# A change to a kernel

A Trainium2 kernel in Tile for eight cores. Each change is traced through the code before it is run; then its result is given, and at the end why.

## The inputs

From the reference program:

~~~python
kernel_name = 'mk_vit_tower_d1_tok_img768_r4_a7be16'
~~~

The reference program's inputs, by name, type and shape, before any split over the cores:

~~~text
x: bfloat16 [64, 3, 224, 224]
L0_tok_ln1_g: bfloat16 [768]
L0_tok_ln1_b: bfloat16 [768]
L0_tok_W: bfloat16 [768, 192]
L0_tok_b: bfloat16 [192]
L0_tok_ln2_g: bfloat16 [192]
L0_tok_ln2_b: bfloat16 [192]
L0_attn_w_qkv: bfloat16 [576, 192]
L0_attn_b_qkv: bfloat16 [576]
L0_attn_w_proj: bfloat16 [192, 192]
L0_attn_b_proj: bfloat16 [192]
L0_ffn_ln1_g: bfloat16 [192]
L0_ffn_ln1_b: bfloat16 [192]
L0_ffn_in_w: bfloat16 [576, 192]
L0_ffn_in_b: bfloat16 [576]
L0_ffn_out_w: bfloat16 [192, 192]
L0_ffn_out_b: bfloat16 [192]
L0_ffn_mlp_w1: bfloat16 [192, 768]
L0_ffn_mlp_b1: bfloat16 [768]
L0_ffn_mlp_w2: bfloat16 [768, 192]
L0_ffn_mlp_b2: bfloat16 [192]
L0_ffn_ln2_g: bfloat16 [192]
L0_ffn_ln2_b: bfloat16 [192]
L0_ffn_gate_w: bfloat16 [4, 192]
L0_ffn_gate_b: bfloat16 [4]
L0_ffn_exp_w1: bfloat16 [4, 192, 768]
L0_ffn_exp_b1: bfloat16 [4, 768]
L0_ffn_exp_w2: bfloat16 [4, 768, 192]
L0_ffn_exp_b2: bfloat16 [4, 192]
~~~

## The kernel

This version passes the check below.

~~~python
from itertools import chain
from concourse import mybir
from concourse.masks import make_identity
F32 = mybir.dt.float32
BF = mybir.dt.bfloat16
ALU = mybir.AluOpType
ACTF = mybir.ActivationFunctionType
NG = 2
NT = 7
P = 112
D = 192
GC = NT * P
EPS = 1e-5
LO, HI = 1e-30, 1e30
CHUNKS = ((0, 4), (4, 3))
def input_shard_spec():
    return {"x": (("core_a", "core_b", "hbm"), None, None, None)}
class Kern:
    def __init__(self, tc, ins, outs):
        self.tc, self.nc, self.ins, self.out = tc, tc.nc, ins, outs[0]
    def tile(self, shape, dt, name):
        return self.const.tile(shape, dt, name=name)
    def padded(self, shape, name, ones=False, eng=None):
        t = self.tile(shape, BF, name)
        flat = t[96:128].rearrange("p a b c -> p (a b c)" if len(shape) == 4 else "p a b -> p (a b)" if len(shape) == 3 else "p a b c d -> p (a b c d)")
        (eng or self.nc.vector).memset(flat.bitcast(F32), 0.0)
        if ones:
            flat = t[96:97, 1].rearrange("p a b -> p (a b)") if len(shape) == 4 else t[96:97, 1]
            (eng or self.nc.vector).memset(flat.bitcast(mybir.dt.uint32), 0x3F803F80)
        return t
    def mm(self, shape, dt, name):
        return self.pmm.tile(shape, dt, name=name, tag="mm")
    def load_x(self, g, X):
        for b in range(4):
            for wh in range(2):
                for c in range(3):
                    src = self.ins["x"][4 * g + b, c, :, wh * P:wh * P + P].rearrange("(h q) w -> h q w", q=16)
                    lo = 56 * wh + 14 * b
                    eng = self.nc.sync if g else (self.nc.sync, self.nc.scalar, self.nc.gpsimd)[c]
                    eng.dma_start(out=X[lo:lo + 14, g, c], in_=src)
    def row_bcast(self, name, n=P):
        t = self.tile([n, D], BF, name=f"bc_{name}")
        self.nc.gpsimd.dma_start(out=t[:], in_=self.ins[name][None, :].to_broadcast([n, D]))
        return t
    def setup_a(self):
        nc, ins = self.nc, self.ins
        self.wtg = self.hp.tile([128, 2, 6, D], BF, name="wtg", tag="hT")
        wt = self.wtg[:, 0]
        nc.scalar.dma_start(out=wt.rearrange("r (ph c) e -> r ph c e", ph=2),
                            in_=ins["L0_tok_W"][:, :].rearrange("(ph r c) e -> r ph c e", ph=2, c=3))
        self.g1 = self.tile([128, 6], BF, "g1")
        self.b1 = self.tile([128, 6], BF, "b1")
        for t, n in ((self.g1, "L0_tok_ln1_g"), (self.b1, "L0_tok_ln1_b")):
            nc.scalar.dma_start(out=t[:].rearrange("r (ph c) -> r ph c", ph=2),
                                in_=ins[n][:].rearrange("(ph r c) -> r ph c", ph=2, c=3))
        self.ident = self.tile([128, 128], BF, "ident")
        make_identity(nc, self.ident[:])
        self.ones = self.tile([128, 128], BF, "ones")
        nc.vector.memset(self.ones[:], 1.0)
        self.mhalf = self.tile([P, NT], F32, "mhalf")
        nc.vector.memset(self.mhalf[:], -0.5)
        self.eps = self.tile([P, 1], F32, "eps")
        nc.vector.memset(self.eps[:], EPS)
        junk = self.tile([P, 1], F32, "junk")
        nc.scalar.activation(out=junk[:], in_=self.eps[:], func=ACTF.Sqrt)
    def setup(self):
        nc, ins = self.nc, self.ins
        wt, wg, g1, b1 = self.wtg[:, 0], self.wtg[:, 1], self.g1, self.b1
        nc.vector.tensor_tensor(out=wg, in0=wt, in1=g1[:].unsqueeze(2).to_broadcast([128, 6, D]), op=ALU.mult)
        b1bc = self.work.tile([128, 6, P], BF, name="b1bc", tag="xk")
        nc.vector.tensor_copy(out=b1bc[:], in_=b1[:].unsqueeze(2).to_broadcast([128, 6, P]))
        ps = self.mm([128, 2, D], F32, "ps_c")
        for i in range(6):
            nc.tensor.matmul(ps[:, 0, :], lhsT=self.ones[:], rhs=wg[:, i, :], start=i == 0, stop=i == 5)
        for i in range(6):
            nc.tensor.matmul(ps[:P, 1, :], lhsT=b1bc[:, i, :], rhs=wt[:, i, :], start=i == 0, stop=i == 5)
        cs = self.tmp.tile([128, D], F32, name="cs")
        nc.scalar.mul(cs[:], ps[:, 0, :], 1.0 / 768)
        self.wc = self.tile([128, 6, D + 1], BF, "wc")
        nc.vector.tensor_tensor(out=self.wc[:, :, 0:D], in0=wg, in1=cs[:].unsqueeze(1).to_broadcast([128, 6, D]), op=ALU.subtract)
        nc.vector.memset(self.wc[:, :, D:D + 1], 1.0)
        tb = self.row_bcast("L0_tok_b")
        self.cbc = self.tile([P, D], F32, "cbc")
        nc.vector.tensor_tensor(out=self.cbc[:], in0=ps[:P, 1, :], in1=tb[:], op=ALU.add)
        self.g2 = self.row_bcast("L0_tok_ln2_g")
        self.b2 = self.row_bcast("L0_tok_ln2_b")
        self.turn = 0
        self.wqk = [self.padded([128, 2, 2, 12, 16], f"wqk{l}") for l in range(2)]
        self.wv = [self.padded([128, 2, 12, 16], f"wv{l}") for l in range(2)]
        self.wpt = [self.padded([128, 2, D], f"wpt{l}") for l in range(2)]
        self.xTs = [self.padded([128, 2, GC], f"xT{i}", True, None if i < 2 else nc.gpsimd) for i in range(3)]
        self.ks = [self.padded([128, 2, GC], f"k{i}", eng=nc.gpsimd if i == 0 else None) for i in range(2)]
        for i, t in enumerate(self.ks):
            (nc.vector if i else nc.gpsimd).memset(t[96:97].rearrange("p a b -> p (a b)").bitcast(mybir.dt.uint32), 0x3F803F80)
        self.recs = self.tile([128, 2 * NG * 4, 2, 12], F32, "recs")
        self.qm = [self.xp.tile([128, 2, 6, GC], BF, name="qm0", tag="X")]
        flat = self.qm[0][:].rearrange("p a b c -> p (a b c)")
        nc.gpsimd.memset(flat[:96].bitcast(F32), 0.0)
        nc.vector.memset(flat[96:128].bitcast(mybir.dt.uint32), 0xC300C300)
        self.aTs = [self.padded([128, 2, NT * 2, 56], f"aT{i}", True, nc.gpsimd) for i in range(2)]
        self.gw = self.padded([128, 2, 4], "gw", eng=nc.gpsimd)
        self.w1 = self.padded([128, 2, 5, 768], "w1", eng=nc.gpsimd)
        self.tri = self.tile([P, NT, 4, 4], F32, "tri")
        nc.gpsimd.memset(self.tri[:], 0.0)
        for e in range(1, 4):
            nc.gpsimd.memset(self.tri[:, :, e, 0:e], 1.0)
    def setup_attn(self, l):
        nc, ins = self.nc, self.ins
        wq, bq, wp, bp = (("L0_attn_w_qkv", "L0_attn_b_qkv", "L0_attn_w_proj", "L0_attn_b_proj") if l == 1 else
                          ("L0_ffn_in_w", "L0_ffn_in_b", "L0_ffn_out_w", "L0_ffn_out_b"))
        stage = self.pp.tile([97, 2112], BF, name=f"stage{l}", tag="pt")
        nat = stage[:96, 0:1152].rearrange("r (a k) -> r a k", a=6)
        natp = stage[:96, 1152:1536].rearrange("r (a k) -> r a k", a=2)
        bt = stage[96:97, 1536:2112]
        nc.scalar.dma_start(out=nat, in_=ins[wq][:, :].rearrange("(a r) k -> r a k", r=96))
        nc.scalar.dma_start(out=natp, in_=ins[wp][:, :].rearrange("(a r) k -> r a k", r=96))
        nc.gpsimd.dma_start(out=bt, in_=ins[bq][None, :])
        wqk, wv, wpt = self.wqk[l - 1], self.wv[l - 1], self.wpt[l - 1]
        order = "k (d h) -> k h d" if l == 1 else "k (h d) -> k h d"
        for kk in range(2):
            ps = self.mm([96, 576], BF, "ps_w")
            for a in range(6):
                nc.tensor.transpose(ps[:, a * 96:(a + 1) * 96], nat[:, a, kk * 96:(kk + 1) * 96], self.ident[:96, :96])
            for s in range(3):
                src = ps[:, s * D:(s + 1) * D].rearrange(order, h=12)
                dst = wv[:96, kk] if s == 2 else wqk[:96, kk, s]
                nc.vector.tensor_copy(out=dst, in_=src)
        for s in range(3):
            src = bt[:, s * D:(s + 1) * D].rearrange(order, h=12)
            dst = wv[96:97, 1] if s == 2 else wqk[96:97, 1, s]
            nc.vector.tensor_copy(out=dst, in_=src)
        ps = self.mm([96, 2, D], BF, "ps_wp")
        for kk in range(2):
            for o in range(2):
                nc.tensor.transpose(ps[:, kk, o * 96:(o + 1) * 96], natp[:, o, kk * 96:(kk + 1) * 96], self.ident[:96, :96])
        nc.vector.tensor_copy(out=wpt[:96], in_=ps[:])
        nc.gpsimd.dma_start(out=wpt[96:97, 1, :], in_=ins[bp][None, :])
        return wqk, wv, wpt
    def setup_ffn(self):
        nc, ins = self.nc, self.ins
        w1 = self.w1
        w2 = self.tile([128, 5, 6, D], BF, "w2")
        for kk in range(2):
            nc.sync.dma_start(out=w1[:96, kk, 4, :], in_=ins["L0_ffn_mlp_w1"][kk * 96:(kk + 1) * 96, :])
            nc.sync.dma_start(out=w1[:96, kk, 0:4, :], in_=ins["L0_ffn_exp_w1"][:, kk * 96:(kk + 1) * 96, :].rearrange("e k h -> k e h"))
        nc.gpsimd.dma_start(out=w1[96:97, 1, 4, :], in_=ins["L0_ffn_mlp_b1"][None, :])
        nc.gpsimd.dma_start(out=w1[96:97, 1, 0:4, :], in_=ins["L0_ffn_exp_b1"][:, :][None, :, :])
        nc.sync.dma_start(out=w2[:, 4], in_=ins["L0_ffn_mlp_w2"][:, :].rearrange("(m r) e -> r m e", r=128))
        for e in range(4):
            nc.sync.dma_start(out=w2[:, e], in_=ins["L0_ffn_exp_w2"][e].rearrange("(m r) e -> r m e", r=128))
        self.w2 = w2
        gn = self.tile([4, D], BF, "gn")
        nc.gpsimd.dma_start(out=gn[:], in_=ins["L0_ffn_gate_w"][:, :])
        ps = self.mm([96, 2, 4], BF, "ps_g")
        for kk in range(2):
            nc.tensor.transpose(ps[:, kk, :], gn[:, kk * 96:(kk + 1) * 96], self.ident[:4, :4])
        nc.vector.tensor_copy(out=self.gw[:96], in_=ps[:])
        nc.gpsimd.dma_start(out=self.gw[96:97, 1, :], in_=ins["L0_ffn_gate_b"][None, :])
        self.eb2 = self.tile([4, D], BF, "eb2")
        nc.gpsimd.dma_start(out=self.eb2[:], in_=ins["L0_ffn_exp_b2"][:, :])
        self.mb2 = self.row_bcast("L0_ffn_mlp_b2")
        self.aff = {}
        for k in (1, 2):
            g = self.tile([96, 2, 2], BF, f"aff{k}")
            nc.gpsimd.dma_start(out=g[:, 0, :], in_=ins[f"L0_ffn_ln{k}_g"][:].rearrange("(a r) -> r a", r=96))
            nc.gpsimd.dma_start(out=g[:, 1, :], in_=ins[f"L0_ffn_ln{k}_b"][:].rearrange("(a r) -> r a", r=96))
            gf = self.tile([96, 2, 2], F32, f"afff{k}")
            nc.vector.tensor_copy(out=gf[:], in_=g[:])
            self.aff[k] = gf
    def rsqrt(self, out, var, eps, act=False):
        nc = self.nc
        if act:
            nc.scalar.activation(out=out, in_=var, func=ACTF.Sqrt, bias=self.eps[:])
            nc.vector.reciprocal(out=out, in_=out)
            return
        nc.gpsimd.tensor_scalar(out=out, in0=var, scalar1=eps, scalar2=None, op0=ALU.add)
        nc.gpsimd.tensor_tensor(out=out, in0=out, in1=self.mhalf[:, 0:out.shape[-1]], op=ALU.pow)
    def stats(self, src, t0, n, want_var=False, act=False):
        nc = self.nc
        st = self.work.tile([P, 4, 6], F32, name="st", tag="st")
        mv = self.work.tile([P, 4, 2], F32, name="mv", tag="mv", bufs=4)
        for i in range(n):
            nc.vector.bn_stats(out=st[:, i, :], in_=src[:, t0 + i, :])
            nc.vector.bn_aggr(out=mv[:, i, :], in_=st[:, i, :])
        rs = self.work.tile([P, 4], F32, name="rstd", tag="rstd", bufs=4)
        self.rsqrt(rs[:, 0:n], mv[:, 0:n, 1], EPS, act)
        return (mv[:, :, 0], rs) if not want_var else (mv[:, :, 0], rs, mv[:, :, 1])
    def apply(self, dst, d0, src, t0, n, mean, rstd, act=False):
        nc = self.nc
        if act:
            off = self.work.tile([P, 4], F32, name="off", tag="off")
            nc.vector.scalar_tensor_tensor(out=off[:, 0:n], in0=mean[:, 0:n], scalar=-1.0, in1=rstd[:, 0:n], op0=ALU.mult, op1=ALU.mult)
        for i in range(n):
            if act and i % 2:
                nc.scalar.activation(out=dst[:, d0 + i, :], in_=src[:, t0 + i, :], func=ACTF.Identity, scale=rstd[:, i:i + 1], bias=off[:, i:i + 1])
            else:
                nc.vector.tensor_scalar(out=dst[:, d0 + i, :], in0=src[:, t0 + i, :], scalar1=mean[:, i:i + 1],
                                        scalar2=rstd[:, i:i + 1], op0=ALU.subtract, op1=ALU.mult)
    def new_xT(self):
        self.turn += 1
        return self.xTs[self.turn % 3]
    def flip(self, xT, src, s0, t0, n, aff=None, img=False):
        nc = self.nc
        for kk in range(2):
            ps = self.mm([96, 4 * P], BF, "psT")
            for i in range(n):
                nc.tensor.transpose(ps[:, i * P:(i + 1) * P], src[:, s0 + i, kk * 96:(kk + 1) * 96], self.ident[:P, :P])
            dst, sp = xT[:96, kk, t0 * P:(t0 + n) * P], ps[:, 0:n * P]
            if img:
                dst = xT[:96, kk, :].rearrange("k (b u h) -> k u b h", b=4, h=14)[:, 2 * t0:2 * (t0 + n)]
                sp = sp.rearrange("k (u b h) -> k u b h", b=4, h=14)
            if aff is None:
                nc.vector.tensor_copy(out=dst, in_=sp)
            else:
                nc.vector.tensor_scalar(out=dst, in0=sp, scalar1=aff[:, 0, kk:kk + 1], scalar2=aff[:, 1, kk:kk + 1],
                                        op0=ALU.mult, op1=ALU.add)
    def tok(self, g, X, h0):
        nc = self.nc
        act = g == 0
        ssq = self.tile([P, NT], F32, f"ssq{g}")
        y = self.big.tile([P, NT, D + 1], F32, name=f"yr{g}", tag="b1")
        def pixels(t):
            xs = self.work.tile([P, 768], BF, name="xs", tag="xs", bufs=3)
            nc.vector.tensor_copy(out=xs[:].rearrange("p (a w) -> p a w", w=16),
                                  in_=X[:, g, :, :, t * 16:(t + 1) * 16].rearrange("p c q w -> p (c q) w"))
            sq = self.work.tile([P, 768], BF, name="sq", tag="sq", bufs=1)
            nc.scalar.activation(out=sq[:], in_=xs[:], func=ACTF.Square, accum_out=ssq[:, t:t + 1])
            ps = self.psS.tile([128, 6, P], BF, name="psX", tag="S")
            for ph in range(2):
                for c in range(3):
                    nc.tensor.transpose(ps[:, ph * 3 + c, :], xs[:, c * 256 + ph * 128:c * 256 + (ph + 1) * 128], self.ident[:P, :P])
            xk = self.work.tile([128, 6, P], BF, name="xk", tag="xk")
            nc.vector.tensor_copy(out=xk[:], in_=ps[:])
            py = self.mm([128, 2, 256], F32, "py")
            for i in range(6):
                nc.tensor.matmul(py[:P, 0, 0:D + 1], lhsT=xk[:, i, :], rhs=self.wc[:, i, :], start=i == 0, stop=i == 5)
            (nc.vector.tensor_copy if g else nc.scalar.copy)(out=y[:, t, :], in_=py[:P, 0, 0:D + 1])
        if not act:
            for t in range(NT):
                pixels(t)
                yield
        for t0, n in CHUNKS:
            if act:
                for t in range(t0, t0 + n):
                    pixels(t)
                    yield
            m = self.work.tile([P, NT], F32, name="m", tag="m")
            rs = self.work.tile([P, NT], F32, name="rs", tag="rs")
            sl = slice(t0, t0 + n)
            nc.vector.tensor_scalar(out=m[:, 0:n], in0=y[:, sl, D], scalar1=1.0 / 768, scalar2=None, op0=ALU.mult)
            nc.vector.tensor_tensor(out=m[:, 0:n], in0=m[:, 0:n], in1=m[:, 0:n], op=ALU.mult)
            nc.vector.scalar_tensor_tensor(out=rs[:, 0:n], in0=ssq[:, sl], scalar=1.0 / 768, in1=m[:, 0:n], op0=ALU.mult, op1=ALU.subtract)
            self.rsqrt(rs[:, 0:n], rs[:, 0:n], EPS, g == 0)
            for t in range(t0, t0 + n):
                nc.vector.scalar_tensor_tensor(out=y[:, t, 0:D], in0=y[:, t, 0:D], scalar=rs[:, t - t0:t - t0 + 1], in1=self.cbc[:], op0=ALU.mult, op1=ALU.add)
            yield
            z = self.work.tile([P, 4, D], BF, name="z", tag="z")
            mean, rs2 = self.stats(y[:, :, 0:D], t0, n, act=g == 0)
            yield
            self.apply(z, 0, y[:, :, 0:D], t0, n, mean, rs2, act)
            veng = nc.vector if act else nc.gpsimd
            bc = lambda v: v[:].unsqueeze(1).to_broadcast([P, n, D])
            veng.tensor_tensor(out=z[:, 0:n, :], in0=z[:, 0:n, :], in1=bc(self.g2), op=ALU.mult)
            veng.tensor_tensor(out=h0[:, sl, :], in0=z[:, 0:n, :], in1=bc(self.b2), op=ALU.add)
            yield
    def qkv(self, l, g, xT, W, s_):
        nc = self.nc
        wqk, wv, wpt = W
        q = self.qkp.tile([96, 2, GC], BF, name=f"q{l}{g}", tag="q")
        k = self.ks[g]
        qm = self.qm[g]
        early = l == 1 and g == 0
        v = self.qkp.tile([P, 4, 2, 12, 17], BF, name=f"v{l}{g}", tag="v")
        nc.gpsimd.memset(v[:, :, :, :, 16:17], 1.0)
        def bank(odd, shape, name):
            return self.psS.tile(shape, F32, name=name, tag="S") if early and odd else self.mm(shape, F32, name)
        def evac(odd):
            return nc.scalar.copy if early and odd else nc.vector.tensor_copy
        for m in range(2):
            for s in range(2):
                for ip in range(2):
                    ps = bank(ip, [96, 392], "psqk")
                    cols = slice(ip * 392, ip * 392 + 392)
                    for kk in range(2):
                        nc.tensor.matmul(ps[:], lhsT=wqk[:, kk, s].rearrange("k h d -> k (h d)")[:, m * 96:(m + 1) * 96],
                                         rhs=xT[:, kk, cols], start=kk == 0, stop=kk == 1)
                    evac(ip)(out=(k if s else q)[:96, m, cols], in_=ps[:])
                    yield
                if s == 0:
                    for i in range(6):
                        (nc.gpsimd if early and m == 0 and i % 2 else nc.sync).dma_start(out=qm[16 * i:16 * i + 16, m, i, :], in_=q[16 * i:16 * i + 16, m])
            for b in range(2 * m, 2 * m + 2):
                ps = bank(b % 2, [P, 2, D], "psv")
                for ch in range(2):
                    for kk in range(2):
                        lhs = xT[:, kk, b * 196 + 84 * ch:b * 196 + 84 * ch + P]
                        nc.tensor.matmul(ps[:, ch, :], lhsT=lhs, rhs=wv[:, kk].rearrange("k h d -> k (h d)"), start=kk == 0, stop=kk == 1)
                evac(b % 2)(out=v[:, b, :, :, 0:16], in_=ps[:].rearrange("p c (h d) -> p c h d", d=16))
                yield
        s_.update(k=k, qm=qm, v=v, wpt=wpt)
    def row_max(self, k, qm, b):
        nc = self.nc
        nm = self.work.tile([128, 2, 12], F32, name="nm", tag="nm", bufs=1)
        for m in range(2):
            for qc in range(2):
                for i3 in range(2):
                    S = self.psS.tile([128, 2, 512], F32, name="Sm", tag="S")
                    for j in range(3):
                        i = 3 * i3 + j
                        nc.tensor.matmul(S[:, j // 2, (j % 2) * 196:(j % 2) * 196 + 196], lhsT=qm[:96, m, i, b * 196 + 68 * qc:b * 196 + 68 * qc + 128],
                                         rhs=k[:96, m, b * 196:(b + 1) * 196], start=True, stop=True, skip_group_check=True)
                    for j in range(3):
                        nc.vector.reduce_max(out=nm[:, qc, 6 * m + 3 * i3 + j:6 * m + 3 * i3 + j + 1],
                                             in_=S[:, j // 2, (j % 2) * 196:(j % 2) * 196 + 196], axis=mybir.AxisListType.X)
        nb = self.work.tile([128, 2, 12], BF, name="nb", tag="nb", bufs=1)
        nc.vector.tensor_scalar(out=nb[:], in0=nm[:], scalar1=-1.0, scalar2=None, op0=ALU.mult)
        nt = self.work.tile([12, 196], BF, name="nt", tag="nt", bufs=1)
        for qc in range(2):
            ps = self.mm([12, 128], BF, "pnm")
            nc.tensor.transpose(ps[:], nb[:, qc, :], self.ident[:])
            nc.vector.tensor_copy(out=nt[:, 68 * qc:68 * qc + 128], in_=ps[:])
        for m in range(2):
            nc.sync.dma_start(out=qm[96:97, m, :, b * 196:(b + 1) * 196], in_=nt[6 * m:6 * m + 6, :])
    def core(self, l, g, s_, safe=False):
        nc = self.nc
        k, qm, v = s_["k"], s_["qm"], s_["v"]
        aT = self.aTs[g]
        for b in range(4):
            if safe:
                self.row_max(k, qm, b)
            po = self.ppo.tile([128, 2, 12, 17], F32, name="po", tag="po")
            for m in range(2):
                for pr in range(3):
                    S = self.psS.tile([128, 2, 512], F32, name="S", tag="S")
                    for ch in range(2):
                        nc.tensor.matmul(S[:P, ch, 0:392], lhsT=k[:, m, b * 196 + 84 * ch:b * 196 + 84 * ch + P],
                                         rhs=qm[:, m, 2 * pr:2 * pr + 2, b * 196:(b + 1) * 196], start=True, stop=True)
                    pt = self.pp.tile([P, 2, 392], BF, name="pt", tag="pt")
                    nc.scalar.activation(out=pt[:], in_=S[:P, :, 0:392], func=ACTF.Exp, scale=0.25)
                    for i in range(2):
                        h = 6 * m + 2 * pr + i
                        for qc in range(2):
                            for ch in range(2):
                                kn = 84 if ch == 0 else P
                                c0 = i * 196 + 68 * qc
                                nc.tensor.matmul(po[:, qc, h, :], lhsT=pt[:kn, ch, c0:c0 + 128], rhs=v[:kn, b, ch, h, :],
                                                 start=ch == 0, stop=ch == 1, skip_group_check=True)
                    yield
            rec = self.recs[:, (2 * l - 2 + g) * 4 + b].unsqueeze(3)
            nc.vector.reciprocal(out=rec, in_=po[:, :, :, 16:17])
            at = self.work.tile([128, 2, 12, 16], BF, name="at", tag="at")
            nc.vector.tensor_tensor(out=at[:], in0=po[:, :, :, 0:16], in1=rec.to_broadcast([128, 2, 12, 16]), op=ALU.mult)
            pt = self.mm([96, 2, 2, 128], BF, "pat")
            for kk in range(2):
                for qc in range(2):
                    nc.tensor.transpose(pt[:, kk, qc, :], at[:, qc].rearrange("p h d -> p (h d)")[:, kk * 96:(kk + 1) * 96], self.ident[:])
            for qc, (u0, u1, c0) in enumerate(((0, 9, 0), (9, 14, 58))):
                nc.vector.tensor_copy(out=aT[:96, :, u0:u1, b * 14:(b + 1) * 14],
                                      in_=pt[:, :, qc, c0:c0 + 14 * (u1 - u0)].rearrange("k a (u h) -> k a u h", h=14))
    def safe_sums(self):
        nc = self.nc
        flat = self.recs[:].rearrange("p a q h -> p (a q h)")
        ok = self.work.tile([128, 8 * NG * 24], BF, name="ok", tag="xs", bufs=3)
        okp = self.work.tile([128, 1], BF, name="okp", tag="okp", bufs=1)
        nc.vector.tensor_scalar(out=ok[:], in0=flat, scalar1=LO, scalar2=None, op0=ALU.is_gt)
        nc.vector.scalar_tensor_tensor(out=ok[:], in0=flat, scalar=HI, in1=ok[:], op0=ALU.is_lt, op1=ALU.mult)
        nc.vector.tensor_reduce(out=okp[:], in_=ok[:], axis=mybir.AxisListType.X, op=ALU.min)
        ps = self.mm([1, 1], F32, "psf")
        nc.tensor.matmul(ps[:], lhsT=okp[:], rhs=self.ones[:, 0:1], start=True, stop=True)
        n = self.work.tile([1, 1], mybir.dt.int32, name="fine", tag="fine", bufs=1)
        nc.vector.tensor_copy(out=n[:], in_=ps[:])
        return n
    def add_proj(self, g, s_, res, out):
        nc = self.nc
        aT, wpt = self.aTs[g], s_["wpt"]
        for t0 in range(0, NT, 2):
            n = min(2, NT - t0)
            ps = self.mm([P, 2, D], F32, "psp")
            for i in range(n):
                t = t0 + i
                for kk in range(2):
                    nc.tensor.matmul(ps[:, i, :], lhsT=aT[:, kk, 2 * t:2 * t + 2, :].rearrange("k u p -> k (u p)"), rhs=wpt[:, kk, :], start=kk == 0, stop=kk == 1)
            nc.vector.tensor_tensor(out=out[:, t0:t0 + n, :], in0=ps[:, 0:n, :], in1=res[:, t0:t0 + n, :], op=ALU.add)
            yield
    def expert(self, e, xT, t0, n, hT=None):
        nc = self.nc
        if hT is None:
            hT = self.hp.tile([128, 6, 4 * P], BF, name="hT", tag="hT")
        N = n * P
        for mp in range(3):
            S = self.psS.tile([128, 2, 512], F32, name="S", tag="S")
            for i in range(2):
                m = 2 * mp + i
                for kk in range(2):
                    nc.tensor.matmul(S[:, i, 0:N], lhsT=self.w1[:, kk, e, m * 128:(m + 1) * 128],
                                     rhs=xT[:, kk, t0 * P:t0 * P + N], start=kk == 0, stop=kk == 1)
            nc.scalar.activation(out=hT[:, 2 * mp:2 * mp + 2, 0:N], in_=S[:, :, 0:N], func=ACTF.Gelu)
        return hT
    def w2mm(self, e, hT, ps, i):
        for m in range(6):
            self.nc.tensor.matmul(ps, lhsT=hT[:, m, i * P:(i + 1) * P], rhs=self.w2[:, e, m, :], start=m == 0, stop=m == 5)
    def ffn_in(self, g, s_):
        nc = self.nc
        x1 = s_["x1"]
        if "xT" not in s_:
            s_["xT"], s_["x1b"] = self.xTs[2 - g], self.big.tile([P, NT, D], F32, name=f"x1b{g}", tag="b1")
        xT, x1b = s_["xT"], s_["x1b"]
        for t0, n in CHUNKS:
            self.flip(xT, x1, t0, t0, n)
            yield
        nc.gpsimd.tensor_tensor(out=x1b[:], in0=x1[:], in1=self.mb2[:].unsqueeze(1).to_broadcast([P, NT, D]), op=ALU.add)
        yield
    def mlp(self, g, s_):
        nc = self.nc
        xT, x2, h1 = s_["xT"], s_["x1b"], s_["h1"]
        xTe = s_["xTe"] = self.xTs[2 * g]
        xm = self.work.tile([P, NT, D], BF, name=f"xm{g}", tag="xn")
        hs, ms = [], []
        s_["hs"] = hs
        for t0, n in CHUNKS:
            hs.append(self.expert(4, xT, t0, n))
            yield
        for hT, (t0, n) in zip(hs, CHUNKS):
            for i in range(n):
                ps = self.mm([P, D], F32, "psm")
                self.w2mm(4, hT, ps[:], i)
                nc.vector.tensor_tensor(out=x2[:, t0 + i, :], in0=ps[:], in1=x2[:, t0 + i, :], op=ALU.add)
            ms.append(self.stats(x2, t0, n))
            yield
        for (mean, rs), (t0, n) in zip(ms, CHUNKS):
            self.apply(xm, t0, x2, t0, n, mean, rs)
            self.flip(xTe, xm, t0, t0, n, self.aff[2])
            yield
        nc.gpsimd.tensor_tensor(out=x2[:], in0=x2[:], in1=h1[:], op=ALU.add)
    def gate(self, g, s_):
        nc = self.nc
        xT, base, h1 = s_["xTe"], s_["x1b"], s_["h1"]
        pg = self.mm([P, NT, 4], F32, "pg")
        for t in range(NT):
            for kk in range(2):
                nc.tensor.matmul(pg[:, t, :], lhsT=xT[:, kk, t * P:(t + 1) * P], rhs=self.gw[:, kk, :], start=kk == 0, stop=kk == 1)
        W = lambda n, s: self.work.tile(s, F32, name=f"{n}{g}", tag=n)
        yield
        lg = W("lg", [P, NT, 4])
        nc.vector.tensor_copy(out=lg[:], in_=pg[:])
        sh = [P, NT, 4, 4]
        le, lo = lg[:].unsqueeze(3).to_broadcast(sh), lg[:].unsqueeze(2).to_broadcast(sh)
        c1, c2 = W("c1", sh), W("c2", sh)
        nc.vector.tensor_tensor(out=c1[:], in0=lo, in1=le, op=ALU.is_gt)
        nc.vector.tensor_tensor(out=c2[:], in0=lo, in1=le, op=ALU.is_equal)
        nc.vector.tensor_tensor(out=c2[:], in0=c2[:], in1=self.tri[:], op=ALU.mult)
        nc.vector.tensor_tensor(out=c1[:], in0=c1[:], in1=c2[:], op=ALU.add)
        sel, tmp, ss = W("sel", [P, NT, 4]), W("tmp", [P, NT, 4]), W("ss", [P, NT, 1])
        nc.vector.reduce_sum(out=sel[:].unsqueeze(3), in_=c1[:], axis=mybir.AxisListType.X)
        nc.vector.tensor_scalar(out=sel[:], in0=sel[:], scalar1=1.5, scalar2=None, op0=ALU.is_lt)
        nc.vector.tensor_tensor(out=tmp[:], in0=sel[:], in1=lg[:], op=ALU.mult)
        nc.vector.reduce_sum(out=ss[:], in_=tmp[:], axis=mybir.AxisListType.X)
        nc.vector.scalar_tensor_tensor(out=tmp[:], in0=ss[:].to_broadcast([P, NT, 4]), scalar=-0.5, in1=lg[:], op0=ALU.mult, op1=ALU.add)
        yield
        nc.scalar.activation(out=tmp[:], in_=tmp[:], func=ACTF.Tanh)
        nc.vector.tensor_scalar(out=tmp[:], in0=tmp[:], scalar1=0.5, scalar2=0.5, op0=ALU.mult, op1=ALU.add)
        gt = W("gt", [P, NT, 4])
        nc.vector.tensor_tensor(out=gt[:], in0=tmp[:], in1=sel[:], op=ALU.mult)
        gb = self.work.tile([P, NT, 4], BF, name=f"gb{g}", tag="gb")
        nc.vector.tensor_copy(out=gb[:], in_=gt[:])
        pgt = self.mm([4, GC], BF, "pgt")
        for t in range(NT):
            nc.tensor.transpose(pgt[:, t * P:(t + 1) * P], gb[:, t, :], self.ident[:P, :P])
        yield
        gT = self.work.tile([4, GC], BF, name=f"gT{g}", tag="gT")
        nc.vector.tensor_copy(out=gT[:], in_=pgt[:])
        for t0 in range(0, NT, 2):
            n = min(2, NT - t0)
            ps = self.mm([P, 2, D], F32, "psb")
            for i in range(n):
                nc.tensor.matmul(ps[:, i, :], lhsT=gT[:, (t0 + i) * P:(t0 + i + 1) * P], rhs=self.eb2[:], start=True, stop=True)
            nc.vector.tensor_tensor(out=base[:, t0:t0 + n, :], in0=ps[:, 0:n, :], in1=base[:, t0:t0 + n, :], op=ALU.add)
        s_["gt"] = gt
    def experts(self, g, s_):
        nc = self.nc
        xT, base, res = s_["xTe"], s_["x1b"], s_["h0"]
        def second(e, hT, t0, n):
            gt = s_["gt"]
            for i in range(n):
                ps = self.mm([P, D], F32, "pse")
                self.w2mm(e, hT, ps[:], i)
                t = t0 + i
                nc.vector.scalar_tensor_tensor(out=(res if e == 3 else base)[:, t, :], in0=ps[:], scalar=gt[:, t, e:e + 1],
                                               in1=base[:, t, :], op0=ALU.mult, op1=ALU.add)
        last = None
        for t0, n in CHUNKS:
            for e in range(4):
                hT = self.expert(e, xT, t0, n)
                if last:
                    second(*last)
                last = (e, hT, t0, n)
                yield
        second(*last)
    def share(self, g, res, t0=0, n=NT, last=False):
        nc, tc = self.nc, self.tc
        if t0 == 0:
            self.every = self.xp.tile([P, 8 * NT * D], BF, name=f"every{g}", tag="X")
        every = self.every[:, 8 * t0 * D:8 * (t0 + n) * D].rearrange("p (r f) -> p r f", r=8)
        with tc.collective(replica_groups=[list(range(8))], shared_outs=[every], sems=1) as cc:
            (recv,) = cc.sems
            cc.remote_dma_broadcast_einops(every, res[:, t0:t0 + n].rearrange("p t e -> p (t e)"), remote_sem=recv, repeat="R p f -> S p R f")
            cc.wait_inc(recv, 16, acquire=[every])
        for r in range(0, 8, 4):
            for wh in range(2):
                out = self.out[:].rearrange("(r g b) (h w t) e -> w g (b h) r (t e)", g=NG, b=4, w=2, t=NT)[wh, g]
                out = out[:, r:r + 4, t0 * D:(t0 + n) * D]
                eng = nc.scalar if last and wh else nc.sync
                eng.dma_start(out=out, in_=every[56 * wh:56 * wh + 56, r:r + 4])
    def run(self):
        nc, tc = self.nc, self.tc
        with (tc.sbuf_pool(name="const", bufs=1) as self.const, tc.sbuf_pool(name="xp", bufs=2) as self.xp,
              tc.sbuf_pool(name="work", bufs=2) as self.work, tc.sbuf_pool(name="tmp", bufs=1) as self.tmp, tc.sbuf_pool(name="big", bufs=2) as self.big, tc.sbuf_pool(name="xt", bufs=2) as self.xt,
              tc.sbuf_pool(name="qkp", bufs=2) as self.qkp, tc.sbuf_pool(name="pp", bufs=4) as self.pp,
              tc.sbuf_pool(name="hp", bufs=3) as self.hp,
              tc.psum_pool(name="psS", bufs=2) as self.psS, tc.psum_pool(name="pmm", bufs=2) as self.pmm,
              tc.psum_pool(name="ppo", bufs=2) as self.ppo):
            X = self.xp.tile([P, NG, 3, 16, P], BF, name="X", tag="X")
            self.setup_a()
            self.load_x(0, X)
            self.setup()
            W1 = self.setup_attn(1)
            self.load_x(1, X)
            st = [dict(h0=self.tile([P, NT, D], BF, f"h0_{g}"), h1=self.tile([P, NT, D], BF, f"h1_{g}")) for g in range(NG)]
            A, B = st
            def first(g):
                yield from self.tok(g, X, st[g]["h0"])
                if g == 1:
                    qm = self.xp.tile([128, 2, 6, GC], BF, name="qm1", tag="X")
                    nc.gpsimd.memset(qm[:96].rearrange("p a b c -> p (a b c)").bitcast(F32), 0.0)
                    nc.sync.dma_start(out=qm[96:128], in_=self.qm[0][96:128])
                    self.qm.append(qm)
                yield from self.prep1(g, st[g], W1)
            def second(g):
                yield from self.add_proj(g, st[g], st[g]["h0"], st[g]["h1"])
                yield from self.prep2(g, st[g], W2[0])
            def third(g):
                yield from self.add_proj(g, st[g], st[g]["x"], st[g]["x1"])
                yield from self.ffn_in(g, st[g])
            def go(gen, n=1):
                for _ in range(n):
                    next(gen, None)
            W2 = []
            def late():
                W2.append(self.setup_attn(2))
                self.setup_ffn()
                yield
            f0, f1 = first(0), first(1)
            for _ in range(8):
                next(f0)
            self.weave(self.head(f0, 9), self.head(f1, 7), 0.8)
            self.weave(f0, None)
            junk = self.tile([P, 1], F32, "junk2")
            nc.scalar.activation(out=junk[:], in_=self.eps[:], func=ACTF.Exp)
            self.weave(self.core(1, 0, A), chain(f1, late()), 1.5)
            self.weave(self.core(1, 1, B), second(0), 1.3)
            self.weave(self.core(2, 0, A), second(1), 1.3)
            self.weave(self.core(2, 1, B), third(0), 0.5)
            n = self.safe_sums()
            mA, mB, gA, gB, eA = self.mlp(0, A), self.mlp(1, B), self.gate(0, A), self.gate(1, B), self.experts(0, A)
            go(mA, 2)
            self.weave(third(1), None)
            fine = nc.values_load(n[0:1, 0:1], min_val=0, max_val=128, skip_runtime_bounds_check_because="a count of at most 128 partitions")
            with tc.If(fine < 128, preferred_fallthrough_block=False):
                for l, prep in ((1, lambda g: self.prep1(g, st[g], W1)), (2, second)):
                    for g in range(NG):
                        self.weave(prep(g), None)
                        self.weave(self.core(l, g, st[g], True), None)
                for g in range(NG):
                    self.weave(third(g), None)
                for hT, (t0, n) in zip(A["hs"], CHUNKS):
                    self.expert(4, A["xT"], t0, n, hT)
            go(mA, 2)
            go(mB)
            go(mA)
            go(mB)
            go(mA, 2)
            go(gA)
            go(mB)
            go(gA)
            go(mB)
            go(eA)
            go(gA, 2)
            go(mB)
            go(eA)
            go(mB, 2)
            go(gB)
            go(eA)
            go(gB)
            go(eA)
            go(gB)
            go(eA)
            go(gB)
            self.weave(eA, None)
            self.share(0, A["h0"])
            eB = self.experts(1, B)
            go(eB, 5)
            self.share(1, B["h0"], *CHUNKS[0])
            self.weave(eB, None)
            self.share(1, B["h0"], *CHUNKS[1], last=True)
    def head(self, gen, n):
        for _ in range(n):
            next(gen)
            yield
    def weave(self, main, side, ratio=0.0):
        due = 0.0
        for _ in main:
            due += ratio
            while side is not None and due >= 1.0:
                due -= 1.0
                next(side, None)
        for _ in side or ():
            pass
    def prep1(self, g, s_, W):
        h0 = s_["h0"]
        xn = self.work.tile([P, NT, D], BF, name=f"xa{g}", tag="xn")
        xT = self.new_xT()
        for t0, n in CHUNKS:
            mean, rs = self.stats(h0, t0, n, act=g == 0)
            yield
            self.apply(xn, t0, h0, t0, n, mean, rs, g == 0)
            self.flip(xT, xn, t0, t0, n, img=True)
            yield
        yield from self.qkv(1, g, xT, W, s_)
    def prep2(self, g, s_, W):
        nc = self.nc
        h1 = s_["h1"]
        if "x" not in s_:
            s_["x"] = self.work.tile([P, NT, D], BF, name=f"x{g}", tag="x")
            s_["x1"] = self.work.tile([P, NT, D], BF, name=f"x1{g}", tag="x1")
        x = s_["x"]
        xn = self.work.tile([P, NT, D], BF, name=f"xb{g}", tag="xn")
        xT = self.new_xT()
        mv = s_["mv"] = self.work.tile([P, NT, 2], F32, name=f"mv2{g}", tag="mv2")
        for t0, n in CHUNKS:
            st = self.work.tile([P, 4, 6], F32, name="st", tag="st")
            for i in range(n):
                nc.vector.bn_stats(out=st[:, i, :], in_=h1[:, t0 + i, :])
                nc.vector.bn_aggr(out=mv[:, t0 + i, :], in_=st[:, i, :])
            r2 = self.work.tile([P, 4], F32, name=f"r2{g}", tag="r2")
            nc.gpsimd.tensor_scalar(out=r2[:, 0:n], in0=mv[:, t0:t0 + n, 1], scalar1=1.0 + EPS, scalar2=EPS * EPS, op0=ALU.mult, op1=ALU.add)
            nc.gpsimd.tensor_tensor(out=r2[:, 0:n], in0=r2[:, 0:n], in1=self.mhalf[:, 0:n], op=ALU.pow)
            yield
            self.apply(xn, t0, h1, t0, n, mv[:, t0:t0 + n, 0], r2)
            yield
            self.flip(xT, xn, t0, t0, n, self.aff[1], img=True)
            yield
        yield from self.qkv(2, g, xT, W, s_)
        rs = self.work.tile([P, NT], F32, name=f"rx{g}", tag="rx")
        self.rsqrt(rs[:], mv[:, :, 1], EPS)
        for t in range(NT):
            nc.gpsimd.tensor_scalar(out=x[:, t, :], in0=h1[:, t, :], scalar1=mv[:, t, 0:1], scalar2=rs[:, t:t + 1], op0=ALU.subtract, op1=ALU.mult)
        yield
def kernel(tc, ins, outs):
    Kern(tc, ins, outs).run()
~~~

## The check

Each version is built for the chip and then run in the instruction-level simulator with its race detector on. The run must end, and the outputs must be finite and agree with the reference within bounds. A version can fail by a data race, a semaphore race, a deadlock, NaN or inf, wrong values, a read of memory that it has not written, or a refusal by the build. The simulator fills memory that was never written with NaN and refuses most reads of bytes that still belong to an earlier tile. Tile gives a tile its slot at its first write; tiles of one tag take their slots in the order in which the code first writes them, while other ready work may be reordered; a deadlock over slots is found when the kernel is built. The race detector takes semaphore waits and drains, with what follows from them, as order. Queue order serves between TensorE's matmuls and transposes, except in the row-tile case below; on another engine it does not order a compute instruction's write after an earlier compute instruction's read, whatever the distance. It also counts as data races, when nothing orders them, two engines on one PSUM bank and 32-partition quadrant, reads included; two matmuls from different row tiles of one tiling mode into one bank and quadrant; and two Pool instructions in which different Q7 cores both read or both write the same 16 partitions, the cores being counted from each operand's start partition. A wait on an engine's compute instruction covers its earlier compute instructions. Most reads of SBUF or PSUM bytes last written under another tensor's name are refused, padding included.

## Change 1, to the kernel above

~~~diff
--- before.py
+++ after.py
@@ -36,7 +36,8 @@
                 for c in range(3):
                     src = self.ins["x"][4 * g + b, c, :, wh * P:wh * P + P].rearrange("(h q) w -> h q w", q=16)
                     lo = 56 * wh + 14 * b
-                    eng = self.nc.sync if g else (self.nc.sync, self.nc.scalar, self.nc.gpsimd)[c]
+                    turn = (self.nc.sync, self.nc.gpsimd, self.nc.sync, self.nc.gpsimd, self.nc.sync, self.nc.scalar)
+                    eng = self.nc.sync if g else turn[(3 * wh + c)]
                     eng.dma_start(out=X[lo:lo + 14, g, c], in_=src)
     def row_bcast(self, name, n=P):
         t = self.tile([n, D], BF, name=f"bc_{name}")
@@ -94,9 +95,9 @@
             (nc.vector if i else nc.gpsimd).memset(t[96:97].rearrange("p a b -> p (a b)").bitcast(mybir.dt.uint32), 0x3F803F80)
         self.recs = self.tile([128, 2 * NG * 4, 2, 12], F32, "recs")
         self.qm = [self.xp.tile([128, 2, 6, GC], BF, name="qm0", tag="X")]
-        flat = self.qm[0][:].rearrange("p a b c -> p (a b c)")
-        nc.gpsimd.memset(flat[:96].bitcast(F32), 0.0)
-        nc.vector.memset(flat[96:128].bitcast(mybir.dt.uint32), 0xC300C300)
+        self.zt = self.tile([128, 588], BF, "zt")
+        nc.gpsimd.memset(self.zt[:96].bitcast(F32), 0.0)
+        nc.gpsimd.memset(self.zt[96:128].bitcast(mybir.dt.uint32), 0xC300C300)
         self.aTs = [self.padded([128, 2, NT * 2, 56], f"aT{i}", True, nc.gpsimd) for i in range(2)]
         self.gw = self.padded([128, 2, 4], "gw", eng=nc.gpsimd)
         self.w1 = self.padded([128, 2, 5, 768], "w1", eng=nc.gpsimd)
@@ -104,6 +105,10 @@
         nc.gpsimd.memset(self.tri[:], 0.0)
         for e in range(1, 4):
             nc.gpsimd.memset(self.tri[:, :, e, 0:e], 1.0)
+    def clear_queries(self, qm):
+        for m in range(2):
+            self.nc.sync.dma_start(out=qm[:, m].rearrange("p b c -> p (b c)").rearrange("p (r f) -> p r f", f=588),
+                                   in_=self.zt[:].unsqueeze(1).to_broadcast([128, 8, 588]))
     def setup_attn(self, l):
         nc, ins = self.nc, self.ins
         wq, bq, wp, bp = (("L0_attn_w_qkv", "L0_attn_b_qkv", "L0_attn_w_proj", "L0_attn_b_proj") if l == 1 else
@@ -112,8 +117,8 @@
         nat = stage[:96, 0:1152].rearrange("r (a k) -> r a k", a=6)
         natp = stage[:96, 1152:1536].rearrange("r (a k) -> r a k", a=2)
         bt = stage[96:97, 1536:2112]
-        nc.scalar.dma_start(out=nat, in_=ins[wq][:, :].rearrange("(a r) k -> r a k", r=96))
-        nc.scalar.dma_start(out=natp, in_=ins[wp][:, :].rearrange("(a r) k -> r a k", r=96))
+        nc.sync.dma_start(out=nat, in_=ins[wq][:, :].rearrange("(a r) k -> r a k", r=96))
+        nc.sync.dma_start(out=natp, in_=ins[wp][:, :].rearrange("(a r) k -> r a k", r=96))
         nc.gpsimd.dma_start(out=bt, in_=ins[bq][None, :])
         wqk, wv, wpt = self.wqk[l - 1], self.wv[l - 1], self.wpt[l - 1]
         order = "k (d h) -> k h d" if l == 1 else "k (h d) -> k h d"
@@ -525,14 +530,14 @@
             self.setup()
             W1 = self.setup_attn(1)
             self.load_x(1, X)
+            self.clear_queries(self.qm[0])
             st = [dict(h0=self.tile([P, NT, D], BF, f"h0_{g}"), h1=self.tile([P, NT, D], BF, f"h1_{g}")) for g in range(NG)]
             A, B = st
             def first(g):
                 yield from self.tok(g, X, st[g]["h0"])
                 if g == 1:
                     qm = self.xp.tile([128, 2, 6, GC], BF, name="qm1", tag="X")
-                    nc.gpsimd.memset(qm[:96].rearrange("p a b c -> p (a b c)").bitcast(F32), 0.0)
-                    nc.sync.dma_start(out=qm[96:128], in_=self.qm[0][96:128])
+                    self.clear_queries(qm)
                     self.qm.append(qm)
                 yield from self.prep1(g, st[g], W1)
             def second(g):
@@ -555,7 +560,7 @@
             self.weave(self.head(f0, 9), self.head(f1, 7), 0.8)
             self.weave(f0, None)
             junk = self.tile([P, 1], F32, "junk2")
-            nc.scalar.activation(out=junk[:], in_=self.eps[:], func=ACTF.Exp)
+            nc.scalar.activation(out=junk[:], in_=A["rs"][:, 0:1], func=ACTF.Exp)
             self.weave(self.core(1, 0, A), chain(f1, late()), 1.5)
             self.weave(self.core(1, 1, B), second(0), 1.3)
             self.weave(self.core(2, 0, A), second(1), 1.3)
@@ -623,6 +628,7 @@
             mean, rs = self.stats(h0, t0, n, act=g == 0)
             yield
             self.apply(xn, t0, h0, t0, n, mean, rs, g == 0)
+            s_["rs"] = rs
             self.flip(xT, xn, t0, t0, n, img=True)
             yield
         yield from self.qkv(1, g, xT, W, s_)
~~~

### Trace

1. The hunks in order.
 - `load_x`: the group 0 loads go to sync, gpsimd, sync, gpsimd, sync, scalar by `3 * wh + c`. They write X (tag "X").
 - `setup`: the two memsets of `qm0` go. `zt` [128, 588] BF in const is new, with two gpsimd memsets.
 - `clear_queries`: two sync DMAs from a broadcast of `zt` into `qm[:, m]`.
 - `setup_attn`: `nat` and `natp` move from scalar to sync. They write `stage` (tag "pt").
 - `run`: `clear_queries(self.qm[0])` after `load_x(1, X)`. For `qm1` it replaces the memset and the copy from `qm[0][96:128]`.
 - `run`: the Exp warm-up reads `A["rs"][:, 0:1]` in place of `self.eps`.
 - `prep1`: stores `s_["rs"] = rs`.

2. `load_x(0)`: `wh=0` gives c=0 sync, c=1 gpsimd, c=2 sync. `wh=1` gives index 3 gpsimd, 4 sync, 5 scalar. The tuple has 6 entries and the index tops out at 5. The destination `X[lo:lo + 14, g, c]` is unchanged, with lo from 0 to 98. Could a HWDGE queue now meet a cast? Group 1 already loads the same `x` on sync into the same BF tile, so the dtypes match. Gpsimd carries 4×2 = 8 loads, the number it carried before.

3. `zt` contents. `zt[:96].bitcast(F32)` is 294 words of zero. `zt[96:128].bitcast(uint32)` is 294 words of 0xC300C300, that is −128 in each BF half. Partitions 0–95 and 96–127 make all 128, and 588 is even, so no byte stays unwritten. The Pool rows are disjoint: cores counted from partition 0 cover 0–95, and from partition 96 cover 96–127. No 16-partition block is written twice.

4. `clear_queries` shapes: `qm[:, m]` is [128, 6, 784], and 6·784 = 4704 = 8·588. Trips: m=0 covers elements 0–4703, m=1 covers 4704–9407, the whole row of 2·6·784 = 9408. For r=0 the run starts at 0, for r=4 at 2352, for r=7 it ends at 4703. The source has a step of 0 over r; the Trainium skill's DMA page permits a repeated source and forbids only a repeated destination, and each destination element is named once. Partition stays dim 0 on both sides. The values equal the removed ones: 0 in rows 0–95, −128 in rows 96–127.

5. Does a reader reach `qm0` before the clear? `qm[16 * i:16 * i + 16, m, i, :]` DMAs in `qkv`, traced when `f0` reaches prep1, come after `clear_queries(self.qm[0])` in the code, and they overlap it. Both are accesses of one tile, so Tile gives the write-after-write a semaphore wait. Sync queue order is not needed. Matmuls read `qm` still later. Closed by the tracked overlap.

6. Slots of tag "X", bufs=2. First writes: X in `load_x(0)`, `qm0` in `clear_queries`, `qm1` inside `first(1)` after `tok(1)`, then `every0`, `every1`. The order is that of the passing version. `qm1` takes X's slot when X's last reader, the pixel copy of `tok(1)` with t=6, has ended; that copy is traced before it. Could the sync queue, held by the `qm1` clear, starve something it waits for? X's loads on sync are earlier sync entries, and the remaining dependencies are earlier in the code. No cycle.

7. The removed copy of `self.qm[0][96:128]` took with it a dependency on `qm0`. The new source is `zt`, written once and never again, so no later write threatens its readers. `row_max` writes only row 96 of each `qm` in the If branch, as before.

8. `stage`. For `setup_attn(2)` the sync DMA waits for a "pt" slot. Core(1,0) yields 24 times and the side advances 1.5 per yield; `f1` has about 6+4+12 steps left, so `late()` is traced near yield 16. `stage2` then waits for earlier `pt` tiles, released by `po` matmuls. Those need A's `qm0`, fed by sync and gpsimd DMAs earlier in the code. Later `pt` tiles wait for `stage2`, but no sync DMA ahead of it needs a later `pt`: those ahead are `f1`'s, whose "mm" tiles come in code order. Backward edges only, so this closes. Dtype and shapes are unchanged, and sync is HWDGE as scalar is.

9. `A["rs"]`. `self.weave(f0, None)` exhausts `f0`, so prep1 for g=0 ran and the key exists; the last store is the chunk (4, 3), whose tile has columns 0–2 written. Column 0 is written on partitions 0–111 by Sqrt then reciprocal. `junk2` is [112, 1] F32, matching.

10. Has `rs`'s slot (tag "rstd", bufs=4) been given away before the read? After that chunk `f0` runs only `qkv`, without stats. `head(f1, 7)` stops in `tok(1)` after 7 pixels, before stats. The read is therefore traced before the next "rstd" tile, and the release depends on it. Could exp overflow? `rs` is 1/sqrt(var+EPS) of `h0`, a layer-normed row times `g2` plus `b2`. That is of order 1 for ordinary gains; overflow needs above 88, a variance near 1e-4. `junk2` feeds nothing. The printed lines do not give the gains.

11. Space, with tiles rounded to 32 bytes, per partition.
 - const: small tiles and ident/ones 672, wc 2336, three row broadcasts 1152, cbc 768, wqk 3072, wv 1536, wpt 1536, xT 9408, k 6272, recs 1536, aT 6272, gw 32, w1 15360, tri 448, w2 11520, gn/eb2/mb2 1152, aff 128, ssq 64, h0/h1 10752, junk2 32: 74048. With `zt` 1184: 75232.
 - xp 2·21504 = 43008. work: xk 2688, xs 4608, sq 1536, z 3072, xn/x/x1 16128, at 1536, c1/c2 1792, gT 3136, the rest 2752: 37248. tmp 768. big 2·5408 = 10816. qkp 12800. pp 4·4224 = 16896. hp 3·5376 = 16128.
 - Total 212896. The limit is 224 − 16 = 208 KiB = 212992. It fits by 96 bytes. The Trainium skill's SBUF page gives about 208 KiB, so the margin is thin but positive.

12. Weighing. No order, shape or value fault was met. The riskiest new access is the broadcast clear of `qm1` into X's slot, closed by Tile's release of X and by the overlap tracking against the `q` DMAs. The residual doubt is the 96-byte space margin, which would show as a build refusal. The forecast is a pass.

Verdict before the run: it passes the check (chance of passing: 84 in 100).

### Result

The version was refused by the build.

~~~text
ValueError: Not enough space for pool "hp" with 15.75 kb per partition, max_allocated=0 in MemoryType.SB. There was 15.6875 kb per partition left
Pool allocated at kernel.py:583
~~~

## Trying a fix

Step 11 counts the space but ends on the wrong side. Pool "hp" needs 3·5376 = 16128 bytes (15.75 kb), while 15.6875 kb, or 16064 bytes, is left: 64 too few. The step's figures leave 16224, so 160 bytes are held outside its sum. The added `zt`, 1184 bytes padded, must shrink.

~~~diff
--- before.py
+++ after.py
@@ -96,5 +96,5 @@
         self.recs = self.tile([128, 2 * NG * 4, 2, 12], F32, "recs")
         self.qm = [self.xp.tile([128, 2, 6, GC], BF, name="qm0", tag="X")]
-        self.zt = self.tile([128, 588], BF, "zt")
+        self.zt = self.tile([128, 392], BF, "zt")
         nc.gpsimd.memset(self.zt[:96].bitcast(F32), 0.0)
         nc.gpsimd.memset(self.zt[96:128].bitcast(mybir.dt.uint32), 0xC300C300)
@@ -108,6 +108,6 @@
     def clear_queries(self, qm):
         for m in range(2):
-            self.nc.sync.dma_start(out=qm[:, m].rearrange("p b c -> p (b c)").rearrange("p (r f) -> p r f", f=588),
-                                   in_=self.zt[:].unsqueeze(1).to_broadcast([128, 8, 588]))
+            self.nc.sync.dma_start(out=qm[:, m].rearrange("p b c -> p (b c)").rearrange("p (r f) -> p r f", f=392),
+                                   in_=self.zt[:].unsqueeze(1).to_broadcast([128, 12, 392]))
     def setup_attn(self, l):
         nc, ins = self.nc, self.ins
~~~

The shorter `zt` takes 800 bytes in place of 1184, so about 16448 bytes are left for the 16128 of "hp", a margin of 320. Twelve runs of 392 elements still cover all 4704 of each `qm[:, m]`, and 392 is even, so both memset views hold. No queue, order or value changes. The remaining risk is a slot deadlock or a race that the space refusal hid; the trace met none. Chance of passing: 87 in 100.

The patched version passed the check.

The run confirms that the smaller `zt` clears the space refusal and that no second fault lay behind it; the patched version was not run on a chip. It cures the fault and keeps every part of the change. It gives up run length: 784 bytes instead of 1176, twelve per row instead of eight. "must shrink" is too strong: 64 bytes saved in any earlier pool would make "hp" fit.

## Why change 1 failed

The rule that decides is that all SBUF pools open at the same time must together fit in what is left per partition. It comes from the build's message; the Trainium skill's SBUF page gives only about 208 KiB. "hp" is the last SBUF pool opened, so growth in any earlier pool can show up there, as that of "const" does here. Before the change "const" had no `zt`, and that left "hp" 1120 bytes more than it needs.

On a chip. The build refuses this version, so no program exists and nothing reaches a chip.

The trace in hindsight. Step 11 went wrong: "It fits by 96 bytes." Its tile sums agree with the code. What was assumed without checking is the limit: the page's figure of about 208 KiB was taken as exactly 212992 bytes, with every byte free for the printed pools. The trace's sum for the pools other than "hp", with what the message says was left, puts the budget at 196768 + 16064 = 212832 bytes.

The same sum showed the danger before the run: `zt` took 1184 bytes out of a nominal 1280, and a 96-byte margin is smaller than an approximate limit can support. Step 12 named the build refusal as a doubt but forecast a pass.

Steps 4, 6 and 10 hold, and the patched version, which keeps what they traced apart from the length and number of the runs, passed.

To carry over. When a change adds an SBUF tile to a nearly full kernel, add up the pools in bytes, and treat a margin of about a hundred bytes against the page's "≈208 KiB" as unsettled until the build accepts it.
